# Projection stage of both layers: software-pipelined schedule of the Vector engine and of the output stores on the sync queue

A Trainium2 kernel in raw Bass, reviewed for correctness before it was run.

## The reference

~~~python
import numpy as np
import jax
import jax.numpy as jnp
def _softmax(x, axis=-1):
    return jax.nn.softmax(x, axis=axis)
def _gelu(x):
    return jax.nn.gelu(x, approximate=True)
def _silu(x):
    return jax.nn.silu(x)
def _sigmoid(x):
    return jax.nn.sigmoid(x)
def _layernorm(x, axis=-1, eps=1e-05):
    m = jnp.mean(x, axis=axis, keepdims=True)
    v = jnp.var(x, axis=axis, keepdims=True)
    return (x - m) / jnp.sqrt(v + eps)
def _scatter_add(tgt, idx, src, axis=0):
    return tgt.at[idx].add(src)
def _segment_sum(src, seg, n):
    return jax.ops.segment_sum(src, seg, n)
kernel_name = 'mk_adaln_d2_jaxref_r4_fc2bb1'
def setup_inputs(seed: int=0):
    np.random.seed(seed)
    _w = jnp.asarray
    def _L0_attn_setup():
        import jax, jax.numpy as jnp
        import numpy as np
        DIM = 256
        NUM_HEADS = 16
        HEAD_DIM = DIM // NUM_HEADS
        WINDOW = 64
        B, L = (2, 512)
        EPS = 1e-05
        INIT_STD = 0.01
        def rmsnorm(x, w):
            x = jnp.clip(x, -10000.0, 10000.0)
            rms = jnp.sqrt(jnp.maximum(jnp.mean(x * x, axis=-1, keepdims=True), EPS) + EPS)
            out = x / rms * w
            return jnp.where(jnp.isfinite(out), out, jnp.zeros_like(out))
        key = jax.random.key(seed)
        ks = jax.random.split(key, 6)
        return {'x': jax.random.normal(ks[0], (B, L, DIM), dtype=jnp.float32), 'wq_w': jax.random.normal(ks[1], (DIM, DIM), dtype=jnp.float32) * INIT_STD, 'wq_b': jnp.zeros((DIM,), jnp.float32), 'wk_w': jax.random.normal(ks[2], (DIM, DIM), dtype=jnp.float32) * INIT_STD, 'wk_b': jnp.zeros((DIM,), jnp.float32), 'wv_w': jax.random.normal(ks[3], (DIM, DIM), dtype=jnp.float32) * INIT_STD, 'wv_b': jnp.zeros((DIM,), jnp.float32), 'wo_w': jax.random.normal(ks[4], (DIM, DIM), dtype=jnp.float32) * INIT_STD, 'wo_b': jnp.zeros((DIM,), jnp.float32), 'qn_w': jnp.ones((HEAD_DIM,), jnp.float32), 'kn_w': jnp.ones((HEAD_DIM,), jnp.float32)}
    _L0_attn_in = _L0_attn_setup()
    def _L0_ffn_setup():
        import jax, jax.numpy as jnp
        import numpy as np
        B, S, D, H, E = (4, 512, 256, 1024, 8)
        EPS = 1e-12
        def _wn(v, g):
            n = jnp.sqrt(jnp.sum(v * v, axis=-1, keepdims=True))
            return v / jnp.maximum(n, EPS) * g[:, None]
        key = jax.random.key(seed)
        ks = jax.random.split(key, 8)
        return {'x': jax.random.normal(ks[0], (B, S, D), dtype=jnp.float32), 'gate_v': jax.random.normal(ks[1], (E, D), dtype=jnp.float32), 'gate_g': jnp.ones((E,), dtype=jnp.float32), 'gate_b': jnp.zeros((E,), dtype=jnp.float32), 'w1_v': jax.random.normal(ks[2], (E, H, D), dtype=jnp.float32), 'w1_g': jnp.ones((E, H), dtype=jnp.float32), 'b1': jnp.zeros((E, H), dtype=jnp.float32), 'w2_v': jax.random.normal(ks[3], (E, D, H), dtype=jnp.float32), 'w2_g': jnp.ones((E, D), dtype=jnp.float32), 'b2': jnp.zeros((E, D), dtype=jnp.float32)}
    _L0_ffn_in = _L0_ffn_setup()
    _L0_c = _w((lambda *s: np.random.randn(*s).astype(np.float32) * 0.05)(4, 256))
    _L0_wmod = _w((lambda *s: np.random.randn(*s).astype(np.float32) * 0.05)(256, 6 * 256) * 256 ** (-0.5))
    def _L1_attn_setup():
        import jax, jax.numpy as jnp
        import numpy as np
        ROPE_THETA = 10000.0
        N_HEAD = 16
        def _rope(x, theta):
            T, D = (x.shape[-2], x.shape[-1])
            pos = jnp.arange(T, dtype=jnp.float32)
            inv_freq = 1.0 / theta ** (jnp.arange(0, D, 2, dtype=jnp.float32) / D)
            freqs = pos[:, None] * inv_freq[None, :]
            cos = jnp.cos(freqs).astype(x.dtype)[None, None]
            sin = jnp.sin(freqs).astype(x.dtype)[None, None]
            x_even = x[..., ::2]
            x_odd = x[..., 1::2]
            rot = jnp.stack((x_even * cos - x_odd * sin, x_even * sin + x_odd * cos), axis=-1)
            return rot.reshape(x.shape)
        key = jax.random.key(seed)
        ks = jax.random.split(key, 5)
        B, T, E = (4, 512, 256)
        s = 0.02
        return {'x': jax.random.normal(ks[0], (B, T, E), jnp.float32), 'Wqkv': jax.random.normal(ks[1], (E, 3 * E), jnp.float32) * s, 'bqkv': jax.random.normal(ks[2], (3 * E,), jnp.float32) * s, 'Wproj': jax.random.normal(ks[3], (E, E), jnp.float32) * s, 'bproj': jax.random.normal(ks[4], (E,), jnp.float32) * s}
    _L1_attn_in = _L1_attn_setup()
    def _L1_ffn_setup():
        import jax, jax.numpy as jnp
        import numpy as np
        E = 8
        TOP_K = 2
        LN_EPS = 1e-05
        def _layernorm(x, g, b):
            mu = jnp.mean(x, axis=-1, keepdims=True)
            var = jnp.var(x, axis=-1, keepdims=True)
            return (x - mu) * jax.lax.rsqrt(var + LN_EPS) * g + b
        key = jax.random.key(seed)
        ks = jax.random.split(key, 4)
        B, T, H, HF = (4, 512, 256, 512)
        s_in = 1.0 / np.sqrt(H)
        s_hid = 1.0 / np.sqrt(HF)
        return {'x': jax.random.normal(ks[0], (B, T, H), dtype=jnp.float32), 'ln_g': jnp.ones((H,), dtype=jnp.float32), 'ln_b': jnp.zeros((H,), dtype=jnp.float32), 'rW': jax.random.normal(ks[1], (H, E), dtype=jnp.float32) * s_in, 'rb': jnp.zeros((E,), dtype=jnp.float32), 'W1': jax.random.normal(ks[2], (E, H, HF), dtype=jnp.float32) * s_in, 'b1': jnp.zeros((E, HF), dtype=jnp.float32), 'W2': jax.random.normal(ks[3], (E, HF, H), dtype=jnp.float32) * s_hid, 'b2': jnp.zeros((E, H), dtype=jnp.float32)}
    _L1_ffn_in = _L1_ffn_setup()
    _L1_c = _w((lambda *s: np.random.randn(*s).astype(np.float32) * 0.05)(4, 256))
    _L1_wmod = _w((lambda *s: np.random.randn(*s).astype(np.float32) * 0.05)(256, 6 * 256) * 256 ** (-0.5))
    _d = {'L0_attn_x': _L0_attn_in['x'], 'L0_attn_wq_w': _L0_attn_in['wq_w'], 'L0_attn_wq_b': _L0_attn_in['wq_b'], 'L0_attn_wk_w': _L0_attn_in['wk_w'], 'L0_attn_wk_b': _L0_attn_in['wk_b'], 'L0_attn_wv_w': _L0_attn_in['wv_w'], 'L0_attn_wv_b': _L0_attn_in['wv_b'], 'L0_attn_wo_w': _L0_attn_in['wo_w'], 'L0_attn_wo_b': _L0_attn_in['wo_b'], 'L0_attn_qn_w': _L0_attn_in['qn_w'], 'L0_attn_kn_w': _L0_attn_in['kn_w'], 'L0_ffn_gate_v': _L0_ffn_in['gate_v'], 'L0_ffn_gate_g': _L0_ffn_in['gate_g'], 'L0_ffn_gate_b': _L0_ffn_in['gate_b'], 'L0_ffn_w1_v': _L0_ffn_in['w1_v'], 'L0_ffn_w1_g': _L0_ffn_in['w1_g'], 'L0_ffn_b1': _L0_ffn_in['b1'], 'L0_ffn_w2_v': _L0_ffn_in['w2_v'], 'L0_ffn_w2_g': _L0_ffn_in['w2_g'], 'L0_ffn_b2': _L0_ffn_in['b2'], 'L0_c': _L0_c, 'L0_wmod': _L0_wmod, 'L1_attn_Wqkv': _L1_attn_in['Wqkv'], 'L1_attn_bqkv': _L1_attn_in['bqkv'], 'L1_attn_Wproj': _L1_attn_in['Wproj'], 'L1_attn_bproj': _L1_attn_in['bproj'], 'L1_ffn_ln_g': _L1_ffn_in['ln_g'], 'L1_ffn_ln_b': _L1_ffn_in['ln_b'], 'L1_ffn_rW': _L1_ffn_in['rW'], 'L1_ffn_rb': _L1_ffn_in['rb'], 'L1_ffn_W1': _L1_ffn_in['W1'], 'L1_ffn_b1': _L1_ffn_in['b1'], 'L1_ffn_W2': _L1_ffn_in['W2'], 'L1_ffn_b2': _L1_ffn_in['b2'], 'L1_c': _L1_c, 'L1_wmod': _L1_wmod}
    _x0 = _d['L0_attn_x']
    _d['L0_attn_x'] = jax.random.normal(jax.random.fold_in(jax.random.key(seed), 1), (4, 1024, 256), dtype=_x0.dtype)
    del _x0
    return _d
def reference(L0_attn_x, L0_attn_wq_w, L0_attn_wq_b, L0_attn_wk_w, L0_attn_wk_b, L0_attn_wv_w, L0_attn_wv_b, L0_attn_wo_w, L0_attn_wo_b, L0_attn_qn_w, L0_attn_kn_w, L0_ffn_gate_v, L0_ffn_gate_g, L0_ffn_gate_b, L0_ffn_w1_v, L0_ffn_w1_g, L0_ffn_b1, L0_ffn_w2_v, L0_ffn_w2_g, L0_ffn_b2, L0_c, L0_wmod, L1_attn_Wqkv, L1_attn_bqkv, L1_attn_Wproj, L1_attn_bproj, L1_ffn_ln_g, L1_ffn_ln_b, L1_ffn_rW, L1_ffn_rb, L1_ffn_W1, L1_ffn_b1, L1_ffn_W2, L1_ffn_b2, L1_c, L1_wmod):
    def _L0_attn_ref(x, wq_w, wq_b, wk_w, wk_b, wv_w, wv_b, wo_w, wo_b, qn_w, kn_w):
        import jax, jax.numpy as jnp
        import numpy as np
        DIM = 256
        NUM_HEADS = 16
        HEAD_DIM = DIM // NUM_HEADS
        WINDOW = 64
        B, L = (2, 512)
        EPS = 1e-05
        INIT_STD = 0.01
        def rmsnorm(x, w):
            x = jnp.clip(x, -10000.0, 10000.0)
            rms = jnp.sqrt(jnp.maximum(jnp.mean(x * x, axis=-1, keepdims=True), EPS) + EPS)
            out = x / rms * w
            return jnp.where(jnp.isfinite(out), out, jnp.zeros_like(out))
        b, l, d = x.shape
        x = x.astype(jnp.float32)
        def proj(w, bias):
            return (x @ w.T + bias).reshape(b, l, NUM_HEADS, HEAD_DIM).transpose(0, 2, 1, 3)
        q = rmsnorm(proj(wq_w, wq_b), qn_w)
        k = rmsnorm(proj(wk_w, wk_b), kn_w)
        v = proj(wv_w, wv_b)
        scale = HEAD_DIM ** (-0.5)
        i = jnp.arange(l)
        allowed = (i[None, :] <= i[:, None]) & (i[:, None] - i[None, :] < WINDOW)
        scores = jnp.einsum('bhqd,bhkd->bhqk', q, k) * scale
        scores = jnp.where(allowed[None, None], scores, -jnp.inf)
        attn = jax.nn.softmax(scores, axis=-1)
        out = jnp.einsum('bhqk,bhkd->bhqd', attn, v)
        out = jnp.where(jnp.isfinite(out), out, jnp.zeros_like(out))
        out = out.transpose(0, 2, 1, 3).reshape(b, l, d)
        return out @ wo_w.T + wo_b
    def _L0_ffn_ref(x, gate_v, gate_g, gate_b, w1_v, w1_g, b1, w2_v, w2_g, b2):
        import jax, jax.numpy as jnp
        import numpy as np
        B, S, D, H, E = (4, 512, 256, 1024, 8)
        EPS = 1e-12
        def _wn(v, g):
            n = jnp.sqrt(jnp.sum(v * v, axis=-1, keepdims=True))
            return v / jnp.maximum(n, EPS) * g[:, None]
        b, s, d = x.shape
        xf = x.reshape(-1, d)
        gw = _wn(gate_v, gate_g)
        gates = jax.nn.softmax(xf @ gw.T + gate_b, axis=-1)
        top_k = min(2, E)
        _, top_idx = jax.lax.top_k(gates, top_k)
        out = jnp.zeros_like(xf)
        for i in range(E):
            mask = jnp.any(top_idx == i, axis=1).astype(xf.dtype)[:, None]
            xm = xf * mask
            W1 = _wn(w1_v[i], w1_g[i])
            h = xm @ W1.T + b1[i]
            h = h * jax.nn.sigmoid(h)
            W2 = _wn(w2_v[i], w2_g[i])
            out = out + mask * (h @ W2.T + b2[i])
        return out.reshape(b, s, d)
    def _L1_attn_ref(x, Wqkv, bqkv, Wproj, bproj):
        import jax, jax.numpy as jnp
        import numpy as np
        ROPE_THETA = 10000.0
        N_HEAD = 16
        def _rope(x, theta):
            T, D = (x.shape[-2], x.shape[-1])
            pos = jnp.arange(T, dtype=jnp.float32)
            inv_freq = 1.0 / theta ** (jnp.arange(0, D, 2, dtype=jnp.float32) / D)
            freqs = pos[:, None] * inv_freq[None, :]
            cos = jnp.cos(freqs).astype(x.dtype)[None, None]
            sin = jnp.sin(freqs).astype(x.dtype)[None, None]
            x_even = x[..., ::2]
            x_odd = x[..., 1::2]
            rot = jnp.stack((x_even * cos - x_odd * sin, x_even * sin + x_odd * cos), axis=-1)
            return rot.reshape(x.shape)
        B, T, E = x.shape
        H = N_HEAD
        D = E // H
        qkv = x @ Wqkv + bqkv
        q, k, v = jnp.split(qkv, 3, axis=-1)
        q = q.reshape(B, T, H, D).transpose(0, 2, 1, 3)
        k = k.reshape(B, T, H, D).transpose(0, 2, 1, 3)
        v = v.reshape(B, T, H, D).transpose(0, 2, 1, 3)
        q = _rope(q, ROPE_THETA)
        k = _rope(k, ROPE_THETA)
        scores = jnp.einsum('bhqd,bhkd->bhqk', q, k) * D ** (-0.5)
        causal = jnp.tril(jnp.ones((T, T), dtype=bool))
        scores = jnp.where(causal[None, None], scores, -jnp.inf)
        weights = jax.nn.softmax(scores, axis=-1)
        out = jnp.einsum('bhqk,bhkd->bhqd', weights, v)
        out = out.transpose(0, 2, 1, 3).reshape(B, T, E)
        return out @ Wproj + bproj
    def _L1_ffn_ref(x, ln_g, ln_b, rW, rb, W1, b1, W2, b2):
        import jax, jax.numpy as jnp
        import numpy as np
        E = 8
        TOP_K = 2
        LN_EPS = 1e-05
        def _layernorm(x, g, b):
            mu = jnp.mean(x, axis=-1, keepdims=True)
            var = jnp.var(x, axis=-1, keepdims=True)
            return (x - mu) * jax.lax.rsqrt(var + LN_EPS) * g + b
        z = _layernorm(x, ln_g, ln_b)
        logits = jnp.einsum('bth,he->bte', z, rW) + rb
        probs = jax.nn.softmax(logits, axis=-1)
        topv, topi = jax.lax.top_k(probs, TOP_K)
        mask = jnp.sum(jax.nn.one_hot(topi, E, dtype=probs.dtype) * topv[..., None], axis=-2)
        denom = jnp.maximum(jnp.sum(mask, axis=-1, keepdims=True), 1e-08)
        w = mask / denom
        hid = jax.nn.gelu(jnp.einsum('bth,ehf->btef', z, W1) + b1, approximate=False)
        outs = jnp.einsum('btef,efh->bteh', hid, W2) + b2
        mixed = jnp.sum(outs * w[..., None], axis=2)
        return x + mixed
    x = L0_attn_x
    mod = (_silu(L0_c) @ L0_wmod).reshape(L0_c.shape[0], 6, 1, -1)
    sa, ca, ga, sb, cb, gb = (mod[:, 0], mod[:, 1], mod[:, 2], mod[:, 3], mod[:, 4], mod[:, 5])
    ga = (2 * (ga >= 0) - 1) * jnp.maximum(jnp.abs(ga), 0.25)
    gb = (2 * (gb >= 0) - 1) * jnp.maximum(jnp.abs(gb), 0.25)
    h = _layernorm(x, axis=-1) * (1 + ca) + sa
    x = x + ga * _L0_attn_ref(h, L0_attn_wq_w, L0_attn_wq_b, L0_attn_wk_w, L0_attn_wk_b, L0_attn_wv_w, L0_attn_wv_b, L0_attn_wo_w, L0_attn_wo_b, L0_attn_qn_w, L0_attn_kn_w)
    h = _layernorm(x, axis=-1) * (1 + cb) + sb
    x = x + gb * _L0_ffn_ref(h, L0_ffn_gate_v, L0_ffn_gate_g, L0_ffn_gate_b, L0_ffn_w1_v, L0_ffn_w1_g, L0_ffn_b1, L0_ffn_w2_v, L0_ffn_w2_g, L0_ffn_b2)
    mod = (_silu(L1_c) @ L1_wmod).reshape(L1_c.shape[0], 6, 1, -1)
    sa, ca, ga, sb, cb, gb = (mod[:, 0], mod[:, 1], mod[:, 2], mod[:, 3], mod[:, 4], mod[:, 5])
    ga = (2 * (ga >= 0) - 1) * jnp.maximum(jnp.abs(ga), 0.25)
    gb = (2 * (gb >= 0) - 1) * jnp.maximum(jnp.abs(gb), 0.25)
    h = _layernorm(x, axis=-1) * (1 + ca) + sa
    x = x + ga * _L1_attn_ref(h, L1_attn_Wqkv, L1_attn_bqkv, L1_attn_Wproj, L1_attn_bproj)
    h = _layernorm(x, axis=-1) * (1 + cb) + sb
    x = x + gb * _L1_ffn_ref(h, L1_ffn_ln_g, L1_ffn_ln_b, L1_ffn_rW, L1_ffn_rb, L1_ffn_W1, L1_ffn_b1, L1_ffn_W2, L1_ffn_b2)
    return x
_drawn_inputs = setup_inputs
def setup_inputs(seed=0):
    import zlib
    import numpy as np
    out = dict(_drawn_inputs(seed))
    spreads = {'L0_attn_wq_b': (0.0, 0.8),
     'L0_attn_wk_b': (0.0, 0.8),
     'L0_attn_wv_b': (0.0, 0.507),
     'L0_attn_wo_b': (0.0, 0.1),
     'L0_attn_qn_w': (1.0, 0.6),
     'L0_attn_kn_w': (1.0, 0.6),
     'L0_ffn_gate_g': (1.0, 0.2),
     'L0_ffn_gate_b': (0.0, 0.1),
     'L0_ffn_w1_g': (1.0, 0.2),
     'L0_ffn_b1': (0.0, 0.308),
     'L0_ffn_w2_g': (1.0, 0.2),
     'L0_ffn_b2': (0.0, 0.1),
     'L1_ffn_ln_g': (1.0, 0.2),
     'L1_ffn_ln_b': (0.0, 0.268),
     'L1_ffn_rb': (0.0, 0.269),
     'L1_ffn_b1': (0.0, 0.661),
     'L1_ffn_b2': (0.0, 0.45)}
    factors = {'L0_attn_wq_w': 8.0,
     'L0_attn_wk_w': 7.089,
     'L0_attn_wv_w': 6.74,
     'L0_attn_wo_w': 3.813,
     'L1_attn_Wqkv': 8.0,
     'L1_attn_bqkv': 8.0,
     'L1_attn_Wproj': 8.0,
     'L1_attn_bproj': 7.753}
    for name, (base, spread) in spreads.items():
        noise = np.random.default_rng([zlib.crc32(name.encode()), seed]).standard_normal(out[name].shape)
        drawn = base * np.exp(spread * noise) if base else spread * noise
        out[name] = jnp.asarray(drawn.astype(out[name].dtype))
    for name, factor in factors.items():
        out[name] = (out[name] * factor).astype(out[name].dtype)
    return out
~~~

## The kernel before

This version deadlocked:

~~~text
DeadlockException: Deadlock detected!
simulate(): machine quiescent with 23 timeline(s) still parked — deadlock:
  core 0 I-1422: parked on SemWait { wait: SyncWait { sync_type: semaphore, id: 143, ant_name: Some("p0_un_ready"), wait_mode: sem_ge_imm, wait_value: Some(1), wait_reg: None }, receive_overhead_ns: 8 }
  core 0 I-1424: parked on DeviceAcquire { device: Engine { engine: Activation, component: WAIT_STAGE }, role: OTHER, parts: DeviceParts { mask: 65535, mode: 0 } }
  core 0 I-1960: parked on DeviceAcquire { device: Engine { engine: PE, component: WAIT_STAGE }, role: OTHER, parts: DeviceParts { mask: 65535, mode: 0 } }
  core 0 I-1960: parked on SemWait { wait: SyncWait { sync_type: semaphore, id: 143, ant_name: Some("p0_un_ready"), wait_mode: sem_ge_imm, wait_value: Some(1), wait_reg: None }, receive_overhead_ns: 29 }
  core 0 I-1961: parked on DeviceAcquire { device: Engine { engine: PE, component: WAIT_STAGE }, role: OTHER, parts: DeviceParts { mask: 65535, mode: 0 } }
  core 0 I-1962: parked on DeviceAcquire { device: Engine { engine: PE, component: WAIT_STAGE }, role: OTHER, parts: DeviceParts { mask: 65535, mode: 0 } }
  core 0 I-1963: parked on DeviceAcquire { device: Engine { engine: PE, component: WAIT_STAGE }, role: OTHER, parts: DeviceParts { mask: 65535, mode: 0 } }
  core 0 I-1965: parked on DeviceAcquire { device: Engine { engine: PE, component: WAIT_STAGE }, role: OTHER, parts: DeviceParts { mask: 65535, mode: 0 } }
[cut]
~~~

Parts that the change does not touch are left out, as marked.

~~~python
from contextlib import ExitStack
import numpy as np
import concourse.bass as bass
from concourse import mybir
ACT = mybir.ActivationFunctionType
ALU = mybir.AluOpType
AX = mybir.AxisListType
F32 = mybir.dt.float32
BF16 = mybir.dt.bfloat16
F16 = mybir.dt.float16
U32 = mybir.dt.uint32
I32 = mybir.dt.int32
P = 128
B, L, D = 4, 1024, 256
N_TOK = B * L
TILES = N_TOK // P
TPB = L // P
DC = D // P
HEADS, HD = 16, 16
HG = 4
STEPS = B * HEADS // HG
WINDOW = 64
EXPERTS = 8
ROWS = 256
XT = 2 * N_TOK // ROWS + EXPERTS
EPS = 1e-5
NEG = -1e30
SLOTS = 6
KROWS = SLOTS * HD
KAUG = KROWS + 3
QK = 4
HALF = 512
HT = HALF // P
def constants():
# ... lines 35 to 45 left out
    out["c_iota"] = np.tile(np.arange(64, dtype=np.float32), (P, 1))
# ... lines 47 to 52 left out
class Program:
# ... lines 54 to 56 left out
    def sb(self, ctx, name, shape, dt=F32):
        return ctx.enter_context(self.nc.sbuf_tensor(name, shape, dt))
    def ps(self, ctx, name, shape, dt=F32):
        return ctx.enter_context(self.nc.psum_tensor(name, shape, dt))
    def sem(self, ctx, name):
        handle = ctx.enter_context(self.nc.semaphore(name))
# ... lines 63 to 80 left out
    def resident(self, ctx):
# ... lines 82 to 89 left out
        keep = lambda n: ctx.enter_context(nc.semaphore(n))
        self.zero_out, self.sent, self.got_in = keep("zero_out"), [keep("sent0"), keep("sent1")], [keep(f"got_in{i}") for i in range(4)]
        self.mod_d = nc.dram_tensor("mod_d", (P, 2, 4, B, D), F32, kind="Internal").ap()
        self.parts_d = nc.dram_tensor("parts_d", (2, 3, QK * P, N_TOK), BF16, kind="Internal").ap()
        self.v_d = nc.dram_tensor("v_d", (2, N_TOK, 2 * D), F32, kind="Internal").ap()
# ... lines 95 to 208 left out
    def project(self, layer):
        nc, d = self.nc, self.dram
        rope = layer == 1
        with ExitStack() as ctx:
            T = f"p{layer}_"
            sb = lambda n, s, t=F32: self.sb(ctx, T + n, s, t)
            sem = lambda n: self.sem(ctx, T + n)
            HEADS_CH = P // HD
            w = sb("w", [P, DC, 3 * D])
            bias = sb("bias", [P, QK])
            nw = sb("nw", [P, 2])
            bv = sb("bv", [P, D])
            aux = sb("aux", [P, P])
            cs = sb("cs", [P, 2, L]) if rope else None
            stats = sb("stats", [P, 2, nc.vector.BN_STATS_DIM])
            mv = sb("mv", [P, 4, 2])
# ... lines 225 to 228 left out
            xn = sb("xn", [P, 4, D])
            hT = sb("hT", [P, 2, DC, HALF])
            raw = sb("raw", [P, 2, HALF]) if not rope else None
            u = sb("u", [P, 4, HALF])
            side = sb("side", [P, 2, HALF])
            rn = sb("rn", [P, 2, HALF]) if rope else sb("rn", [P, 4, HT * HEADS_CH])
            wide = sb("wide", [P, HALF]) if not rope else None
            un = sb("un", [P, 4, HALF])
            rem = sb("rem", [P, 2, HALF])
            part = sb("part", [P, 4, 3, HALF], BF16)
            vt = sb("vt", [P, 2, HT, HEADS, 2 * HD])
            ptr = self.ps(ctx, T + "ptr", [P, 2, 512])
            pqk = self.ps(ctx, T + "pqk", [P, 2, 512])
            pax = self.ps(ctx, T + "pax", [P, 2, 512])
            pv = self.ps(ctx, T + "pv", [P, 2, 512])
            w_in, vt_set = sem("w_in"), sem("vt_set")
            stats_ready, stats_seen, mv_ready, sd_ready, rstd_ready = (sem(n) for n in ("stats_ready", "stats_seen", "mv_ready", "sd_ready", "rstd_ready"))
            xn_ready, tr_done, mod_ready, h_ready, qk_done, v_done, v_ready = (sem(n) for n in ("xn_ready", "tr_done", "mod_ready", "h_ready", "qk_done", "v_done", "v_ready"))
            raw_ready, u_ready, side_ready, aux_done, mean_ready, rn_ready = (sem(n) for n in ("raw_ready", "u_ready", "side_ready", "aux_done", "mean_ready", "rn_ready"))
            rms_ready, wide_ready, spread_done = sem("rms_ready"), sem("wide_ready"), sem("spread_done")
            un_ready, hi_ready, rem_ready, mid_ready, lo_ready = (sem(n) for n in ("un_ready", "hi_ready", "rem_ready", "mid_ready", "lo_ready"))
            part_out = [sem(f"part_out{i}") for i in range(4)]
            v_out = [sem("v_out0"), sem("v_out1")]
            constants_in = 16 * (9 if not rope else 5)
            UNITS = 2 * QK
            AHEAD = 6
            HIGH = 3 if rope else 5
            LAST = HIGH + 2
            def unit(b, k, behind):
                q = k - behind
                if q < 0:
                    b, q = b - 1, q + UNITS
                elif q >= UNITS:
                    b, q = b + 1, q - UNITS
                if isinstance(b, int) and not 0 <= b < B:
                    return None
                return b, q
            def run(eng, slot):
                for k in range(-AHEAD, UNITS):
                    slot(0, k)
                with eng.Fori(1, B - 1) as b:
                    for k in range(UNITS):
                        slot(b, k)
                for k in range(UNITS + LAST + 1):
                    slot(B - 1, k)
            used = lambda count: not isinstance(count, int) or count > 0
            with nc.Block() as block:
                @block.sync
                def _(sp):
                    with nc.allow_non_contiguous_dma(reason="bias and norm columns"):
                        if rope:
                            sp.dma_start(w[:, :, :], d["L1_attn_Wqkv"].rearrange("(c p) n -> p c n", p=P)).then_inc(w_in, 16)
                            sp.dma_start(bias[:, :], d["L1_attn_bqkv"][0:2 * D].rearrange("(c p) -> p c", p=P)).then_inc(w_in, 16)
                            sp.dma_start(bv[:, :], d["L1_attn_bqkv"][2 * D:3 * D].partition_broadcast(P)).then_inc(w_in, 16)
                            sp.dma_start(cs[:, :, :], d["c_rope"]).then_inc(w_in, 16)
                            sp.dma_start(aux[:, :], d["c_swap"]).then_inc(w_in, 16)
                        else:
                            for j, n in enumerate("qkv"):
                                sp.dma_start(w[:, :, j * D:(j + 1) * D], d[f"L0_attn_w{n}_wT"].rearrange("(c p) n -> p c n", p=P)).then_inc(w_in, 16)
                            for j, n in enumerate("qk"):
                                sp.dma_start(bias[:, 2 * j:2 * j + 2], d[f"L0_attn_w{n}_b"].rearrange("(c p) -> p c", p=P)).then_inc(w_in, 16)
                            sp.dma_start(bv[:, :], d["L0_attn_wv_b"].partition_broadcast(P)).then_inc(w_in, 16)
                            sp.dma_start(nw[:, 0:1], d["qn_rep"].rearrange("(p a) -> p a", a=1)).then_inc(w_in, 16)
                            sp.dma_start(nw[:, 1:2], d["kn_rep"].rearrange("(p a) -> p a", a=1)).then_inc(w_in, 16)
                            sp.dma_start(aux[:, :], d["c_heads"]).then_inc(w_in, 16)
                    pd = self.parts_d[layer].rearrange("s (c p) n -> p c s n", p=P)
                    vd = self.v_d[layer].rearrange("(t p) n -> p t n", p=P)
                    with sp.Fori(0, B) as b:
                        for q in range(UNITS):
                            n, half = UNITS * b + q, q // QK
                            sp.wait_ge(lo_ready, n + 1)
                            sp.dma_start(pd[:, q % QK, :, bass.ds((2 * b + half) * HALF, HALF)], part[:, q % 4, :, :]).then_inc(part_out[q % 4], 16)
                            if q % QK == QK - 1:
                                sp.wait_ge(v_ready, n + 1)
                                sp.dma_start(vd[:, bass.ds((2 * b + half) * HT, HT), :], vt[:, half, :, :, :].rearrange("p t h e -> p t (h e)")).then_inc(v_out[half], 16)
                    for half in range(2):
                        sp.wait_ge(v_out[half], 16 * B)
                    for i in range(4):
                        sp.wait_ge(part_out[i], 16 * 2 * B)
                @block.gpsimd
                def _(pool):
                    pool.memset(vt[:, :, :, :, HD + 1:2 * HD], 0.0).then_inc(vt_set, 1)
                    pool.memset(vt[:, :, :, :, HD:HD + 1], 1.0).then_inc(vt_set, 1)
                    pool.memset(eps[:, :], EPS).then_inc(vt_set, 1)
                    pool.wait_ge(w_in, constants_in)
                    def slot(b, k):
                        if not rope and (at := unit(b, k, 1)):
                            n, q = UNITS * at[0] + at[1], at[1]
                            pool.wait_ge(u_ready, n + 1)
                            if used(n - 1):
                                pool.wait_ge(aux_done, n - 1)
                            nc.gpsimd.tensor_tensor(side[:, q % 2, :], u[:, q % 4, :], u[:, q % 4, :], ALU.mult).then_inc(side_ready, 1)
                        if rope and (at := unit(b, k, 1)):
                            n, q = UNITS * at[0] + at[1], at[1]
                            half = q // QK
                            pool.wait_ge(u_ready, n + 1)
                            if used(n - 1):
                                pool.wait_ge(un_ready, n - 1)
                            nc.gpsimd.tensor_tensor(side[:, q % 2, :], u[:, q % 4, :], cs[:, 0, half * HALF:(half + 1) * HALF], ALU.mult).then_inc(side_ready, 1)
                        if at := unit(b, k, LAST):
                            n, q = UNITS * at[0] + at[1], at[1]
                            pool.wait_ge(mid_ready, n + 1)
                            nc.gpsimd.tensor_tensor(part[:, q % 4, 2, :], rem[:, q % 2, :], part[:, q % 4, 1, :], ALU.subtract).then_inc(lo_ready, 1)
                    run(pool, slot)
                @block.vector
                def _(dve):
                    dve.wait_ge(w_in, constants_in)
                    dve.wait_ge(vt_set, 2)
                    def slot(b, k):
                        norm = unit(b, k, -AHEAD)
                        if norm:
                            n, q = UNITS * norm[0] + norm[1], norm[1]
                            nc.vector.bn_stats(stats[:, q % 2, :], self.x[:, bass.ds(n, 1), :].rearrange("p a d -> p (a d)")).then_inc(stats_ready, 1)
                        if at := unit(b, k, 1):
                            n, q = UNITS * at[0] + at[1], at[1]
                            half, t = q // QK, q % QK
                            dve.wait_ge(v_done, n + 1)
                            if t == 0 and used(at[0]):
                                dve.wait_ge(v_out[half], 16 * at[0])
                            nc.vector.tensor_tensor(vt[:, half, t, :, 0:HD], pv[:, q % 2, 0:D].rearrange("p (h e) -> p h e", e=HD),
                                                    bv[:, :].rearrange("p (h e) -> p h e", e=HD), ALU.add).then_inc(v_ready, 1)
                            if not rope:
                                dve.wait_ge(raw_ready, n + 1)
                                if used(n - 3):
                                    dve.wait_ge(un_ready, n - 3)
                                nc.vector.tensor_scalar(u[:, q % 4, :], raw[:, q % 2, :], 1e4, -1e4, ALU.min, ALU.max).then_inc(u_ready, 1)
                        if norm:
                            n, q = UNITS * norm[0] + norm[1], norm[1]
                            dve.wait_ge(stats_ready, n + 1)
                            dve.sem_inc(stats_seen, 1)
                            nc.vector.bn_aggr(mv[:, q % 4, :], stats[:, q % 2, :]).then_inc(mv_ready, 1)
                        if not rope and (at := unit(b, k, 5)):
                            n, q = UNITS * at[0] + at[1], at[1]
                            ch = q % QK
                            dve.wait_ge(spread_done, n + 1)
                            if used(n - 3):
                                dve.wait_ge(rem_ready, n - 3)
                            nc.vector.scalar_tensor_tensor(out=un[:, q % 4, :], in0=u[:, q % 4, :], scalar=nw[:, ch // 2:ch // 2 + 1], in1=pax[:, 1, :],
                                                           op0=ALU.mult, op1=ALU.mult).then_inc(un_ready, 1)
                        if at := unit(b, k, HIGH + 1):
                            n, q = UNITS * at[0] + at[1], at[1]
                            dve.wait_ge(hi_ready, n + 1)
                            if used(n - 1):
                                dve.wait_ge(lo_ready, n - 1)
                            nc.vector.tensor_tensor(rem[:, q % 2, :], un[:, q % 4, :], part[:, q % 4, 0, :], ALU.subtract).then_inc(rem_ready, 1)
                        if at := unit(b, k, 2):
                            n, q = UNITS * at[0] + at[1], at[1]
                            half = q // QK
                            dve.wait_ge(aux_done, n + 1)
                            if not rope:
                                nc.vector.tensor_scalar(rn[:, q % 4, :], pax[:, 0, 0:HT * HEADS_CH], 1.0 / HD, EPS, ALU.mult, ALU.max).then_inc(mean_ready, 1)
                            else:
                                nc.vector.tensor_tensor(rn[:, q % 2, :], pax[:, q % 2, :], cs[:, 1, half * HALF:(half + 1) * HALF], ALU.mult).then_inc(mean_ready, 1)
                        if not rope and (at := unit(b, k, 3)):
                            n, q = UNITS * at[0] + at[1], at[1]
                            dve.wait_ge(rms_ready, n + 1)
                            nc.vector.reciprocal(rn[:, q % 4, :], rn[:, q % 4, :]).then_inc(rn_ready, 1)
                        if at := unit(b, k, 1 - AHEAD):
                            n, q = UNITS * at[0] + at[1], at[1]
                            dve.wait_ge(sd_ready, n + 1)
                            nc.vector.reciprocal(rstd[:, q % 4:q % 4 + 1], sd[:, q % 4:q % 4 + 1]).then_inc(rstd_ready, 1)
                        if rope and (at := unit(b, k, 2)):
                            n, q = UNITS * at[0] + at[1], at[1]
                            dve.wait_ge(side_ready, n + 1)
                            dve.wait_ge(mean_ready, n + 1)
                            if used(n - 3):
                                dve.wait_ge(rem_ready, n - 3)
                            nc.vector.tensor_tensor(un[:, q % 4, :], side[:, q % 2, :], rn[:, q % 2, :], ALU.add).then_inc(un_ready, 1)
                        if at := unit(b, k, 1 - AHEAD):
                            n, q = UNITS * at[0] + at[1], at[1]
                            dve.wait_ge(rstd_ready, n + 1)
                            if used(n - 3):
                                dve.wait_ge(tr_done, n - 3)
                            nc.vector.tensor_scalar(xn[:, q % 4, :], self.x[:, bass.ds(n, 1), :].rearrange("p a d -> p (a d)"), mv[:, q % 4, 0:1], rstd[:, q % 4:q % 4 + 1],
                                                    ALU.subtract, ALU.mult).then_inc(xn_ready, 1)
                    run(dve, slot)
                @block.scalar
                def _(act):
                    act.wait_ge(w_in, constants_in)
                    act.wait_ge(vt_set, 3)
                    def slot(b, k):
                        if not rope and (at := unit(b, k, 4)):
                            n, q = UNITS * at[0] + at[1], at[1]
                            act.wait_ge(rn_ready, n + 1)
                            if used(n):
                                act.wait_ge(spread_done, n)
                            nc.scalar.activation(wide[:, :].rearrange("p (g e) -> p g e", e=HD), rn[:, q % 4, :].unsqueeze(2).broadcast_to([P, HT * HEADS_CH, HD]),
                                                 ACT.Copy).then_inc(wide_ready, 1)
                        if not rope and (at := unit(b, k, 3)):
                            n, q = UNITS * at[0] + at[1], at[1]
                            act.wait_ge(mean_ready, n + 1)
                            nc.scalar.activation(rn[:, q % 4, :], rn[:, q % 4, :], ACT.Sqrt, bias=eps[:, :]).then_inc(rms_ready, 1)
                        if at := unit(b, k, 1 - AHEAD):
                            n, q = UNITS * at[0] + at[1], at[1]
                            act.wait_ge(mv_ready, n + 1)
                            nc.scalar.activation(sd[:, q % 4:q % 4 + 1], mv[:, q % 4, 1:2], ACT.Sqrt, bias=eps[:, :]).then_inc(sd_ready, 1)
                        if at := unit(b, k, 2 - AHEAD):
                            n, q = UNITS * at[0] + at[1], at[1]
                            half, t = q // HT, q % HT
                            if q == 0:
                                if used(n):
                                    act.wait_ge(h_ready, n)
                                for j in range(2):
# ... lines 432 to 435 left out
                            for c in range(DC):
                                a = nc.scalar.activation(hT[:, half, c, t * P:(t + 1) * P], ptr[:, q % 2, c * P:(c + 1) * P], ACT.Identity,
                                                         bias=modb[:, 0, c:c + 1], scale=modb[:, 1, c:c + 1])
                            a.then_inc(h_ready, 1)
                        if at := unit(b, k, 0):
                            n, q = UNITS * at[0] + at[1], at[1]
                            ch = q % QK
                            act.wait_ge(qk_done, n + 1)
                            if not rope:
                                if used(n - 1):
                                    act.wait_ge(u_ready, n - 1)
                                nc.scalar.activation(raw[:, q % 2, :], pqk[:, q % 2, :], ACT.Identity, bias=bias[:, ch:ch + 1]).then_inc(raw_ready, 1)
                            else:
                                if used(n - 3):
                                    act.wait_ge(un_ready, n - 3)
                                nc.scalar.activation(u[:, q % 4, :], pqk[:, q % 2, :], ACT.Identity, bias=bias[:, ch:ch + 1]).then_inc(u_ready, 1)
                        if at := unit(b, k, HIGH):
                            n, q = UNITS * at[0] + at[1], at[1]
                            act.wait_ge(un_ready, n + 1)
                            left = 2 * at[0] + q // 4
                            if used(left):
                                act.wait_ge(part_out[q % 4], 16 * left)
                            nc.scalar.activation(part[:, q % 4, 0, :], un[:, q % 4, :], ACT.Copy).then_inc(hi_ready, 1)
                        if at := unit(b, k, HIGH + 1):
                            n, q = UNITS * at[0] + at[1], at[1]
                            act.wait_ge(rem_ready, n + 1)
                            nc.scalar.activation(part[:, q % 4, 1, :], rem[:, q % 2, :], ACT.Copy).then_inc(mid_ready, 1)
                    run(act, slot)
                @block.tensor
                def _(pe):
                    pe.wait_ge(w_in, constants_in)
                    def slot(b, k):
                        if at := unit(b, k, 2 - AHEAD):
                            n, q = UNITS * at[0] + at[1], at[1]
                            pe.wait_ge(xn_ready, n + 1)
                            if used(n - 1):
                                pe.wait_ge(h_ready, n - 1)
                            for c in range(DC):
                                tr = nc.tensor.transpose(ptr[:, q % 2, c * P:(c + 1) * P], xn[:, q % 4, c * P:(c + 1) * P], self.ident[:, :])
                            tr.then_inc(tr_done, 1)
                        if rope and (at := unit(b, k, 1)):
                            n, q = UNITS * at[0] + at[1], at[1]
                            pe.wait_ge(u_ready, n + 1)
                            if used(n - 1):
                                pe.wait_ge(mean_ready, n - 1)
                            nc.tensor.matmul(pax[:, q % 2, :], aux[:, :], u[:, q % 4, :], start=True, stop=True).then_inc(aux_done, 1)
                        if not rope and (at := unit(b, k, 2)):
                            n, q = UNITS * at[0] + at[1], at[1]
                            pe.wait_ge(side_ready, n + 1)
                            if used(n):
                                pe.wait_ge(mean_ready, n)
                            for t in range(HT):
                                mm = nc.tensor.matmul(pax[:, 0, t * HEADS_CH:(t + 1) * HEADS_CH], side[:, q % 2, t * P:(t + 1) * P],
                                                      aux[:, :].rearrange("p (h e) -> p h e", e=HD)[:, :, 0], start=True, stop=True)
                            mm.then_inc(aux_done, 1)
                        if at := unit(b, k, 0):
                            n, q = UNITS * at[0] + at[1], at[1]
                            half, ch = q // QK, q % QK
                            if ch == 0:
                                pe.wait_ge(h_ready, n + HT)
                            if used(n - 1):
                                if rope:
                                    pe.wait_ge(u_ready, n - 1)
                                else:
                                    pe.wait_ge(raw_ready, n - 1)
                            for c in range(DC):
                                mm = nc.tensor.matmul(pqk[:, q % 2, :], w[:, c, ch * P:(ch + 1) * P], hT[:, half, c, :], start=(c == 0), stop=(c == DC - 1))
                            mm.then_inc(qk_done, 1)
                            if used(n - 1):
                                pe.wait_ge(v_ready, n - 1)
                            for c in range(DC):
                                mm = nc.tensor.matmul(pv[:, q % 2, 0:D], hT[:, half, c, ch * P:(ch + 1) * P], w[:, c, 2 * D:3 * D], start=(c == 0), stop=(c == DC - 1))
                            mm.then_inc(v_done, 1)
                        if not rope and (at := unit(b, k, 4)):
                            n, q = UNITS * at[0] + at[1], at[1]
                            pe.wait_ge(wide_ready, n + 1)
                            if used(n):
                                pe.wait_ge(un_ready, n)
                            for t in range(HT):
                                mm = nc.tensor.matmul(pax[:, 1, t * P:(t + 1) * P], wide[:, t * P:(t + 1) * P], self.ident[:, :], start=True, stop=True)
                            mm.then_inc(spread_done, 1)
                    run(pe, slot)
    def max_units(self, layer):
        out = []
# ... lines 520 to 532 left out
    def exp_units(self, layer):
        out = []
        for c in range(2):
            unit = []
            for j in range(TPB):
                lo, hi = j, (TPB if layer else j + 2)
                lo, hi = max(lo, 4 * c), min(hi, 4 * c + 4)
                if lo < hi:
                    unit.append((j, (lo - 4 * c) * P, (hi - 4 * c) * P))
            out.append(unit)
        return out
    def attend(self, layer):
        nc = self.nc
        with ExitStack() as ctx:
            T = f"a{layer}_"
            SETS = 4
# ... lines 549 to 553 left out
            NP = 4
            probs = sb("probs", [P, NP, 2, HALF])
            mx = sb("mx", [P, 2, HG, TPB])
            nm = sb("nm", [P, HG * TPB])
            nmr = sb("nmr", [HG * TPB, P])
            nmp = sb("nmp", [HG * TPB, 3, P], BF16)
            oT = sb("oT", [P, HALF])
            rden = sb("rden", [P, 4, HG])
            pst = self.ps(ctx, T + "pst", [P, 4, 512])
# ... lines 563 to 573 left out
            NM = len(maxu)
            halves = self.exp_units(layer)
            expu = [(c, k, j, q0, q1, pr) for c in range(2) for k, (j, q0, q1) in enumerate(halves[c]) for pr in range(2)]
            NE = len(expu)
            NV = NE // 2
            mask = self.causal if layer else self.window
            loads = 2 * SLOTS + 1
            SLOT_Q, SLOT_K = (0, 0, 0, 1, 1, 2), (0, 1, 2, 0, 1, 0)
            def load(sp, par, b, hg):
                pd = self.parts_d[layer]
                row = lambda base: bass.ds(hg * (HG * HD) + base, HG * HD)
                for dst, base, slots in ((Qs[par], 0, SLOT_Q), (Ks[par], D, SLOT_K)):
                    for s, part in enumerate(slots):
                        src = pd[part, row(base), bass.ds(b * L, L)].rearrange("(g e) n -> e g n", e=HD)
                        sp.dma_start(dst[s * HD:(s + 1) * HD, :, :], src).then_inc(kq_in[par], 16)
                vsrc = self.v_d[layer][bass.ds(b * L, L), bass.ds(hg * (HG * 2 * HD), HG * 2 * HD)].rearrange("(t p) n -> p t n", p=P)
# ... lines 590 to 594 left out
            def pe_max(pe, par, s, u):
                i, hs, ks, part = maxu[u]
                if u >= 2:
                    pe.wait_ge(m_done, NM * s + u - 1)
                cols = len(ks) * P
                for n, h in enumerate(hs):
                    o = n * cols
                    diag = i in ks
                    mm = nc.tensor.matmul(pmx[:, u % 2, o:o + cols], Qs[par][0:KROWS, h, i * P:(i + 1) * P],
                                          Ks[par][0:KROWS, h, ks[0] * P:ks[0] * P + cols], start=True, stop=not diag, skip_group_check=True)
                    if diag and layer:
                        mm = nc.tensor.matmul(pmx[:, u % 2, o + cols - P:o + cols], self.ident_bf[:, :], mask[:, 0, :], start=False, stop=True, skip_group_check=True)
                    elif diag:
# ... lines 608 to 612 left out
            def pe_st(pe, par, s, u):
# ... lines 614 to 616 left out
                for hh in range(2):
                    h = 2 * pr + hh
                    out = pst[:, 2 * (u % 2) + hh, :]
                    g0, g1 = c * HALF + q0, c * HALF + q1
                    diag = j * P - c * HALF if layer else q0
                    masked = (0 <= diag) if layer else True
                    mm = nc.tensor.matmul(out[:, q0:q1], Ks[par][:, h, j * P:(j + 1) * P], Qs[par][:, h, g0:g1], start=True, stop=not masked, skip_group_check=True)
                    if masked and layer:
                        mm = nc.tensor.matmul(out[:, diag:diag + P], self.ident_bf[:, :], mask[:, 1, :], start=False, stop=True, skip_group_check=True)
                    elif masked:
# ... lines 627 to 629 left out
            def pe_pv(pe, par, s, v):
                c, k, j, q0, q1, _ = expu[2 * v]
                pe.wait_ge(exp_done, NE * s + 2 * v + 2)
                if k == 0 and v > 0:
                    pe.wait_ge(acc_out, 2 * s + 1)
                for h in range(HG):
# ... lines 636 to 660 left out
            plan.append(("oT", 1))
            assert m == NM and plan.index(("oT", 0)) < plan.index(("nmT", 0))
            def pe_body(pe, par, s, maxes):
                for kind, a in plan:
# ... lines 665 to 668 left out
                    elif kind == "oT":
                        pe.wait_ge(norm_done, 2 * s + a + 1)
                        if a == 1 and maxes:
                            pe.wait_ge(nmp_ready, s + 2)
                        pe_oT(pe, s, a)
# ... lines 674 to 678 left out
            def dve_max(dve, s, u):
# ... lines 680 to 682 left out
                src = pmx[:, u % 2, 0:len(hs) * cols].rearrange("p (h n) -> p h n", n=cols)
                nc.vector.tensor_reduce(mx[:, part, hs[0]:hs[0] + len(hs), i], src, AX.X, ALU.max).then_inc(m_done, 1)
            def dve_nm(dve, s):
                dve.wait_ge(m_done, NM * s + NM)
# ... lines 687 to 784 left out
    def out_project(self, layer):
        nc, d = self.nc, self.dram
        with ExitStack() as ctx:
            T = f"o{layer}_"
# ... lines 789 to 845 left out
    def moe(self, layer):
        nc = self.nc
        with ExitStack() as ctx:
            T = f"m{layer}_"
# ... lines 850 to 852 left out
            NH = self.NH
# ... lines 854 to 863 left out
            self.xs_d = nc.dram_tensor(T + "xs_d", (XT * ROWS, 2 * D), F16, kind="Internal").ap()
            self.ys_d = nc.dram_tensor(T + "ys_d", (XT * ROWS, D), F32, kind="Internal").ap()
# ... lines 866 to 874 left out
    def moe_weights(self, layer):
# ... lines 876 to 879 left out
        with ExitStack() as ctx:
# ... lines 881 to 899 left out
            with nc.Block() as block:
# ... lines 901 to 918 left out
                def _(pool):
# ... lines 920 to 922 left out
                    A = 16
# ... lines 924 to 971 left out
                def _(dve):
                    n = [0]
                    def link(ins):
                        n[0] += 1
                        ins.then_inc(ch, 1)
                        dve.wait_ge(ch, n[0])
                    dve.wait_ge(small_in, smalls)
                    if normed:
# ... lines 980 to 984 left out
                    with dve.Fori(0, EXPERTS) as e:
# ... lines 986 to 989 left out
                        if normed:
                            dve.wait_ge(root, e + 1)
                            nc.vector.tensor_scalar(rt[:, :], rt[:, :], 1e-12, None, ALU.max).then_inc(ch, 1)
                            dve.wait_ge(ch, n0 + 3 * e + 1)
                            nc.vector.reciprocal(rt[:, :], rt[:, :]).then_inc(ch, 1)
                            dve.wait_ge(ch, n0 + 3 * e + 2)
                            dve.wait_ge(g2_in, 16 * e + 16)
                            nc.vector.tensor_tensor(rt[:, :], rt[:, :], g2[:, :], ALU.mult).then_inc(ch, 1)
                            dve.wait_ge(ch, n0 + 3 * e + 3)
                            nc.vector.tensor_tensor(st2[:, :, :], st2[:, :, :], rt[:, :].unsqueeze(1).broadcast_to([P, NH, D]), ALU.mult).then_inc(w2_scaled, 1)
                        dve.wait_ge(hi2, e + 1)
# ... lines 1001 to 1008 left out
    def moe_input(self, layer):
        nc, d, T = self.nc, self.dram, self.T
        twice = layer == 1
        with ExitStack() as ctx:
# ... lines 1013 to 1030 left out
            NORMS = 2 if twice else 1
            ROWS_IN = 48 if twice else 32
            K = 2 * (3 * HT + 1) + 5 if twice else 3 * HT + 1 + 2
            with nc.Block() as block:
# ... lines 1035 to 1075 left out
                def _(dve):
                    if twice:
                        dve.wait_ge(lnr_in, 32)
                    with dve.Fori(0, B) as b:
                        dve.wait_ge(rows_in, ROWS_IN * (b + 1))
                        for half in range(2):
                            n = 2 * b + half
                            cnt = [0]
                            def step(ins, wait=True):
                                cnt[0] += 1
                                ins.then_inc(ch, 1)
                                if wait:
                                    dve.wait_ge(ch, K * n + cnt[0])
                            xh = self.x[:, bass.ds(TPB * b + HT * half, HT), :]
                            row = lambda j, src=rows: src[:, j, :].unsqueeze(1).broadcast_to([P, HT, D])
# ... lines 1091 to 1116 left out
                            nc.vector.tensor_tensor(self.zh[:, bass.ds(TPB * b + HT * half, HT), 1, :], z[:, :, :],
                                                    self.zh[:, bass.ds(TPB * b + HT * half, HT), 0, :], ALU.subtract).then_inc(lo_done, 1)
                            dve.wait_ge(lg_done, n + 1)
                            out = self.lg[:, bass.ds(TPB * b + HT * half, HT), :]
# ... lines 1121 to 1128 left out
    def moe_route(self, layer):
        nc, d, T = self.nc, self.dram, self.T
        TE = TILES * EXPERTS
        with ExitStack() as ctx:
# ... lines 1133 to 1143 left out
            M = N_TOK // ROWS
# ... lines 1145 to 1154 left out
            with nc.Block() as block:
# ... lines 1156 to 1176 left out
                def _(dve):
                    n = [0]
                    def link(ins):
                        n[0] += 1
                        ins.then_inc(ch, 1)
                        dve.wait_ge(ch, n[0])
                    tt, ts = nc.vector.tensor_tensor, nc.vector.tensor_scalar
                    lg = self.lg[:, :, :]
# ... lines 1185 to 1252 left out
    def moe_tiles(self, layer):
        nc, d, T, H, NH = self.nc, self.dram, self.T, self.H, self.NH
        func = ACT.Silu if layer == 0 else ACT.Gelu
        PAIRS = ((0, 0), (0, 1), (1, 0))
        with ExitStack() as ctx:
# ... lines 1258 to 1272 left out
            G = NH // 2
# ... lines 1274 to 1377 left out
    def moe_combine(self, layer):
        nc, T = self.nc, self.T
        with ExitStack() as ctx:
            sb = lambda n, s, t=F32: self.sb(ctx, T + n, s, t)
            NG = len(self.got_in)
# ... lines 1383 to 1388 left out
            with nc.Block() as block:
# ... lines 1390 to 1393 left out
                def _(pool):
                    for t in range(TILES):
                        if t >= NG:
                            pool.wait_ge(done, t - NG + 1)
                        for k in range(2):
                            pool.indirect_dma_start(got[:, t % NG, k, :], None, self.ys_d[:, :],
                                                    bass.IndirectOffsetOnAxis(ap=self.slot[:, k, t:t + 1], axis=0)).then_inc(got_in[t % NG], 16)
                @block.vector
                def _(dve):
                    n = [0]
                    def link(ins):
                        n[0] += 1
                        ins.then_inc(ch, 1)
                        dve.wait_ge(ch, n[0])
                    dve.wait_ge(gate_in, 16)
                    for t in range(TILES):
# ... lines 1410 to 1427 left out
def host_layout(inputs):
# ... lines 1429 to 1431 left out
    for n in "qk":
        a[f"{n}n_rep"] = np.tile(a.pop(f"L0_attn_{n}n_w"), P // HD)
# ... lines 1434 to 1440 left out
def kernel(**inputs):
# ... lines 1442 to 1445 left out
    dram = {n: nc.dram_tensor(n, a.shape, mybir.dt.from_np(a.dtype), kind="ExternalInput").ap() for n, a in arrays.items()}
    out = nc.dram_tensor("out", (B, L, D), F32, kind="ExternalOutput").ap()
# ... lines 1448 to 1450 left out
~~~

## The change

The projection stage runs 32 units (four batches, two halves, four channel chunks) through a skewed software pipeline in which each engine handles a different unit in each slot. The change puts the sync engine's stores into the same slot schedule through `run(sp, slot)`: V rows leave one slot behind the matmul, and the bf16 parts leave `LAST` slots behind. On the Vector engine the layer-0 normalised product `un` moves ahead of the clamp that reuses its `u` buffer. Each engine's program order then agrees with the waits between stages.

~~~diff
--- before.py
+++ after.py
@@ -292,16 +292,19 @@
                             sp.dma_start(nw[:, 1:2], d["kn_rep"].rearrange("(p a) -> p a", a=1)).then_inc(w_in, 16)
                             sp.dma_start(aux[:, :], d["c_heads"]).then_inc(w_in, 16)
                     pd = self.parts_d[layer].rearrange("s (c p) n -> p c s n", p=P)
                     vd = self.v_d[layer].rearrange("(t p) n -> p t n", p=P)
-                    with sp.Fori(0, B) as b:
-                        for q in range(UNITS):
-                            n, half = UNITS * b + q, q // QK
-                            sp.wait_ge(lo_ready, n + 1)
-                            sp.dma_start(pd[:, q % QK, :, bass.ds((2 * b + half) * HALF, HALF)], part[:, q % 4, :, :]).then_inc(part_out[q % 4], 16)
+                    def slot(b, k):
+                        if at := unit(b, k, 1):
+                            n, q = UNITS * at[0] + at[1], at[1]
                             if q % QK == QK - 1:
                                 sp.wait_ge(v_ready, n + 1)
-                                sp.dma_start(vd[:, bass.ds((2 * b + half) * HT, HT), :], vt[:, half, :, :, :].rearrange("p t h e -> p t (h e)")).then_inc(v_out[half], 16)
+                                sp.dma_start(vd[:, bass.ds(n - QK + 1, HT), :], vt[:, q // QK, :, :, :].rearrange("p t h e -> p t (h e)")).then_inc(v_out[q // QK], 16)
+                        if at := unit(b, k, LAST):
+                            n, q = UNITS * at[0] + at[1], at[1]
+                            sp.wait_ge(lo_ready, n + 1)
+                            sp.dma_start(pd[:, q % QK, :, bass.ds((2 * at[0] + q // QK) * HALF, HALF)], part[:, q % 4, :, :]).then_inc(part_out[q % 4], 16)
+                    run(sp, slot)
                     for half in range(2):
                         sp.wait_ge(v_out[half], 16 * B)
                     for i in range(4):
                         sp.wait_ge(part_out[i], 16 * 2 * B)
@@ -338,8 +341,16 @@
                         norm = unit(b, k, -AHEAD)
                         if norm:
                             n, q = UNITS * norm[0] + norm[1], norm[1]
                             nc.vector.bn_stats(stats[:, q % 2, :], self.x[:, bass.ds(n, 1), :].rearrange("p a d -> p (a d)")).then_inc(stats_ready, 1)
+                        if not rope and (at := unit(b, k, 5)):
+                            n, q = UNITS * at[0] + at[1], at[1]
+                            ch = q % QK
+                            dve.wait_ge(spread_done, n + 1)
+                            if used(n - 3):
+                                dve.wait_ge(rem_ready, n - 3)
+                            nc.vector.scalar_tensor_tensor(out=un[:, q % 4, :], in0=u[:, q % 4, :], scalar=nw[:, ch // 2:ch // 2 + 1], in1=pax[:, 1, :],
+                                                           op0=ALU.mult, op1=ALU.mult).then_inc(un_ready, 1)
                         if at := unit(b, k, 1):
                             n, q = UNITS * at[0] + at[1], at[1]
                             half, t = q // QK, q % QK
                             dve.wait_ge(v_done, n + 1)
@@ -356,16 +367,8 @@
                             n, q = UNITS * norm[0] + norm[1], norm[1]
                             dve.wait_ge(stats_ready, n + 1)
                             dve.sem_inc(stats_seen, 1)
                             nc.vector.bn_aggr(mv[:, q % 4, :], stats[:, q % 2, :]).then_inc(mv_ready, 1)
-                        if not rope and (at := unit(b, k, 5)):
-                            n, q = UNITS * at[0] + at[1], at[1]
-                            ch = q % QK
-                            dve.wait_ge(spread_done, n + 1)
-                            if used(n - 3):
-                                dve.wait_ge(rem_ready, n - 3)
-                            nc.vector.scalar_tensor_tensor(out=un[:, q % 4, :], in0=u[:, q % 4, :], scalar=nw[:, ch // 2:ch // 2 + 1], in1=pax[:, 1, :],
-                                                           op0=ALU.mult, op1=ALU.mult).then_inc(un_ready, 1)
                         if at := unit(b, k, HIGH + 1):
                             n, q = UNITS * at[0] + at[1], at[1]
                             dve.wait_ge(hi_ready, n + 1)
                             if used(n - 1):
~~~

## The check

The check is the build for the chip, then a run in the instruction-level simulator with its race detector on. The run must end, and the outputs must be finite and agree with the reference within bounds. The ways it can end:

A. it passes
B. a data race: two accesses to the same memory (SBUF, PSUM or DRAM) that nothing orders, a PSUM bank conflict among them
C. a semaphore race: a wait that different increments can meet, or an increment or clear that is not ordered with a wait and can change what the wait sees
D. deadlock or hang: instructions wait on each other for ever, whether the build finds the cycle, the simulator stops, or the run times out
E. NaN or inf turns up in an output or on the way
F. wrong values: finite, but they differ from the reference by more than the check allows
G. a read of memory that was never written or still holds another tile's data, or an access out of bounds
H. the build refuses the kernel: no space, an operand or instruction that the hardware rules do not allow, or a check of the builder such as low-precision accumulation
I. the chip stops the program with an error

## The review, before the run

Write s for the global slot, so that a stage `behind` d handles unit n in slot n+d. The riskiest question is ordering between the in-order engines, followed by buffer reuse.

**Deadlock, layer 0.** These are the program orders in slot s.
- PE: tr(s+4), aux(s-2), qk and v(s), spread(s-4).
- ACT: wide(s-4), rms(s-3), sd(s+5), h(s+4), raw(s), hi(s-5), mid(s-6).
- DVE: bn_stats(s+6), un(s-5), vt and u(s-1), bn_aggr(s+6), rem(s-6), mean(s-2), rn reciprocal(s-3), rstd(s+5), xn(s+5).
- Pool: side(s-1), lo(s-7).
- SP: V store(s-1), part store(s-7).

The old cycle was u(4) in slot 5 waiting `un_ready >= 1` ahead of un(0) on the same engine. Now un(s-5) comes first, and `dve.wait_ge(spread_done, n + 1)` needs spread from slot s-1.

The waits inside one slot between different engines are spread on wide and un, h on tr, raw on qk, hi on un, mid on rem, mean on aux, rn on rms, rstd on sd, side on u, and the stores on vt and lo. With the program orders they form no cycle. Every other wait points to an earlier slot or to an instruction already issued on the same engine: u(n) needs un(n-4) from the same slot, already issued, and hi(n) needs the part store of n-4 from slot n+3.

**V store.** vt(n) with `t == 0` waits `v_out[half] >= 16*b`. The previous store of that half belongs to unit n-5 and is issued in slot n-4. In the old loop it sat behind `lo_ready` for that unit, so the second change was also needed.

**Deadlock, layer 1.** HIGH is 3 and LAST is 5. aux(n), side(n) and un(n) use u from slot n, side from n+1 and mean earlier in slot n+2. hi(n) needs the store of n-4 from slot n+1. No cycle.

**Trip edges.** The prologue covers k=-6..7, the loop b=1..2, and the tail k up to 15 (13 in layer 1). `unit` returns None outside 0..31. The smallest symbolic waits are zero, as in `n - 3` at (b-1,3) with b=1, so none is negative.

**Counts.** `w_in` gets 9 or 5 transfers, matching `constants_in`. Each `part_out[i]` gets 8 stores against `16 * 2 * B`, and each `v_out` gets 4 against `16 * B`. Only one transfer per `part_out` or `v_out` semaphore is in flight, because hi(n) and vt wait for the earlier one before refilling.

**Addresses.** `n - QK + 1` equals (2b+half)*4 for q = 3 and 7, the same rows as before. The part column is unchanged.

**Buffer reuse.**
- `u`: un(n-4) is waited for, and it follows side(n-4) through aux, mean, rn, wide and spread.
- `side`: `aux_done` in layer 0, `un_ready` in layer 1.
- `rn` in layer 0: mean(n+4) in slot n+6 follows un(n), which waited for spread and so for wide.
- `un`: rem(n-4), which itself waited for hi(n-4).
- `rem`: lo(n-2), after mid(n-2).
- `hT`: the transpose of unit n follows qk and v of n-5 on PE.
- `xn`, `raw` and `wide` have explicit waits. `mv` and `sd` are ordered through sd_ready and mv_ready.

**PSUM.** Four two-bank tensors fill the eight banks. Each bank passes back to PE by a wait: `h_ready`, `raw_ready` or `u_ready`, `v_ready`, `mean_ready`, `un_ready`. In layer 0 the `pax` banks are separate. That matters because the Trainium skill's PSUM page says that engines collide per bank and quadrant even at different addresses. The matmuls that share a `pax` bank are complete groups on disjoint columns.

**Reads and numerics.** The columns of `vt` that DVE does not write are memset, and DVE waits `vt_set >= 2`. The arithmetic is untouched, and no new kind of instruction appears.

**Least trust.** The old run stopped early in layer 0, so steady state, layer 1 and the left-out stages after the projection had no proof from that run. In the project code shown, `if used(n - 3):` before the clamp is the tightest point, and it now holds.

Chances: A 0.75, B 0.07, C 0.03, D 0.05, E 0.01, F 0.05, G 0.02, H 0.01, I 0.01.

Forecast: A

## The result

The version passed the check.

## Why

The earlier run decides the first half. It stopped with `p0_un_ready` never reaching 1, so un(0) in layer 0 never finished. The slot order shows why.

**First cycle.** Write s for the slot, so a stage with `behind` d handles unit n in slot n+d. In the old Vector program the clamp of unit s-1 came before un of unit s-5 in every slot. In slot 5 the clamp is unit 4, and `dve.wait_ge(un_ready, n - 3)` asks for 1. The only instruction that raises `un_ready` to 1 is un(0), later in the same slot of the same in-order engine. The engine therefore waited for an instruction queued behind the waiter.

The other waits for the value 1 are spread(1) on the Tensor engine and hi(0) on the Scalar engine. A printed PE line, I-1960, waits for exactly this value, and an Activation instruction is parked too. I-1422 waits for the same value, but its line names no engine. No printed line names the Vector engine.

In the new order un(s-5) stands before the clamp. It waits `dve.wait_ge(spread_done, n + 1)`, and spread(s-5) belongs to slot s-1. Its guard on `rem_ready` asks for rem(n-4), three slots back. The clamp's holder is now earlier in the program.

**Second cycle, hidden behind the first.** In the old sync loop the V store of a half stood after four part stores. Take unit 8 in layer 0. On the Vector engine in slot 9, vt(8) comes first and rem(3) later. vt(8) waits `dve.wait_ge(v_out[half], 16 * at[0])`, that is 16. The store that gives it stood behind the part store of unit 3, which waits for `lo_ready` 4. That needs lo(3), then mid(3), then rem(3), which stands behind vt(8). So the `un` move alone would have met this cycle; that version was not run.

Now `unit(b, k, 1)` issues the V store of unit 3 in slot 4, before any part store. In layer 1 the old order had no such cycle, since rem(3) falls in slot 7.

**Buffers.** The move leaves the guards in place. `u` is refilled only after un(n-4). `un` is refilled only after rem(n-4). `part` is refilled after `act.wait_ge(part_out[q % 4], 16 * left)`; in layer 0 the store of n-4 is in slot n+3 and hi(n) is in slot n+5, and in layer 1 they are in slots n+1 and n+3.

**Counts and addresses.** `run` gives each unit 0 to 31 once, so each `v_out` collects 4 × 16 and each `part_out` 8 × 16, as the final waits ask. `bass.ds(n - QK + 1, HT)` starts at 8b for q = 3 and at 8b + 4 for q = 7, the same rows as before.

**Small slips that would break it.** The clamp has no spare slot. Asking for `n - 2` there, or computing un with `behind` 6, would put the holder after the waiter again. Swapping the stores' delays in the sync slot would, in layer 0, put the V store of unit 3 in slot 10, behind the part store of unit 3 in slot 4, and restore the second cycle. None of these was run.

**Not settled.** The pass does not separate the two moves. It also says nothing of speed.

## On a chip

The activation results on silicon remain open: the Trainium skill's ScalarE page on activation LUTs describes `Sqrt` and `Exp` as table fits with loose error budgets, and the top-2 expert choice downstream can turn a small difference into a different route. Stage timing on a chip may also differ from the simulator's; by the code shown, order rests on semaphore waits and each engine's program order and not on timing, but no chip run is shown.

## The review in hindsight

The forecast was right. The deciding step was writing each engine's program order for one slot and seeing that every wait points to an earlier slot or, inside one slot, forms no cycle with the program orders, with "Now un(s-5) comes first, and `dve.wait_ge(spread_done, n + 1)` needs spread from slot s-1." The negative-wait check at the trip edges and the totals of 8 and 4 stores closed the pipeline's ends.

One statement was left short. "In the old loop it sat behind `lo_ready` for that unit, so the second change was also needed" does not show the cycle. It needs one more link: lo(n-5) depends on rem(n-5), which in layer 0 falls in slot n+1, after vt(n) on the same engine. In layer 1 rem(n-5) falls in slot n-1, so there the old sync order did not close a cycle. The sentence holds for layer 0 only. This did not affect the forecast.

## What to carry to other kernels

In a skewed software pipeline, write down each engine's program order within one slot and turn every wait into the slot and engine of the instruction that satisfies it. A buffer-reuse wait that can be met only by an instruction standing later on the same in-order engine can never be met. Include the sync queue as one of the engines: a store queued behind an unrelated later stage can hold up a buffer that an earlier stage needs. After finding one cycle in a deadlocked run, keep tracing, since the run stops at the first.
